# A change to a kernel

A Trainium2 kernel in raw Bass. Each change is traced through the code before it is run; then its result is given, and at the end why.

## The inputs

From the reference program:

~~~python
kernel_name = 'mk_hybrid_d1_jaxref_r4_ea9ce1'
~~~

The reference program's inputs, by name, type and shape:

~~~text
L0_attn_a_x: float32 [4, 1024, 512]
L0_attn_a_in_proj_w: float32 [2192, 512]
L0_attn_a_conv_w: float32 [1152, 4]
L0_attn_a_conv_b: float32 [1152]
L0_attn_a_dt_bias: float32 [16]
L0_attn_a_A_log: float32 [16]
L0_attn_a_D: float32 [16]
L0_attn_a_norm_w: float32 [1024]
L0_attn_a_out_proj_w: float32 [512, 1024]
L0_attn_b_in_proj_w: float32 [512, 2368]
L0_attn_b_conv_w: float32 [1280, 4]
L0_attn_b_conv_b: float32 [1280]
L0_attn_b_A_log: float32 [64]
L0_attn_b_D: float32 [64]
L0_attn_b_dt_bias: float32 [64]
L0_attn_b_norm_w: float32 [1024]
L0_attn_b_out_proj_w: float32 [1024, 512]
L0_ffn_in_gamma: float32 [512]
L0_ffn_in_beta: float32 [512]
L0_ffn_agg_w: float32 [512, 512]
L0_ffn_agg_b: float32 [512]
L0_ffn_pn_gamma: float32 [512]
L0_ffn_pn_beta: float32 [512]
L0_ffn_d1_w: float32 [512, 2048]
L0_ffn_d1_b: float32 [2048]
L0_ffn_d2_w: float32 [2048, 512]
L0_ffn_d2_b: float32 [512]
L0_ffn_bc_w: float32 [512, 512]
L0_ffn_bc_b: float32 [512]
L0_ffn_gate_w: float32 [512, 512]
L0_ffn_gate_b: float32 [512]
L0_ffn_out_gamma: float32 [512]
L0_ffn_out_beta: float32 [512]
~~~

## The kernel

This version passes the check below. Parts that the changes do not touch are left out, as marked.

~~~python
from contextlib import ExitStack
import concourse.bass as bass
from concourse import mybir
F32 = mybir.dt.float32
F32R = mybir.dt.float32r
BF16 = mybir.dt.bfloat16
ALU = mybir.AluOpType
ACT = mybir.ActivationFunctionType
P = 128
DM = 512
KD = DM // P
E = 1024
# ... lines 13 to 15 left out
SUP = 256
NSUP = TOK // SUP
SUP_PER_BATCH = SEQ // SUP
TAPS = 4
HALO = TAPS - 1
LN_EPS = 1e-5
FLOOR = -104.0
FREE = 2
# ... lines 24 to 36 left out
    for _ in range(count):
# ... lines 38 to 50 left out
        self.tag, self.H, self.HP, self.N = tag, heads, head_dim, state
# ... lines 52 to 56 left out
        self.rows = P
# ... lines 58 to 69 left out
def arenas(nc, ctx):
    words = {"w": KD * (2 * E + 2 * P + 64), "cv": 10 * SUP, "pre": 10 * (HALO + SUP), "z": KE * SUP, "x": 4 * DM}
    return {k: ctx.enter_context(nc.sbuf_tensor(f"shared_{k}", [P, n], F32)) for k, n in words.items()}
# ... lines 73 to 107 left out
class FirstNorm:
# ... lines 109 to 113 left out
    def on_vector(self, dve, link):
# ... lines 115 to 120 left out
        self.nc.vector.tensor_scalar(ln_v[:], mv[:, :, 1], LN_EPS, None, ALU.add).then_inc(self.var_ready, 1)
# ... lines 122 to 129 left out
class FirstGroup:
# ... lines 131 to 135 left out
    def on_vector(self, dve, link):
        stats, mv = self.norm["stats"], self.norm["mv"]
        dve.wait_ge(self.x_loaded, 16)
        for t in range(4):
            ins = self.nc.vector.bn_stats(stats[:, t, :], self.x_in[:, t, :])
        link(ins)
        for t in range(4):
            ins = self.nc.vector.bn_aggr(mv[:, t, :], stats[:, t, :])
        ins.then_inc(self.stats_ready, 1)
    def on_gpsimd(self, pool):
# ... lines 146 to 148 left out
        self.nc.gpsimd.tensor_scalar(v_in[:], mv[:, :, 1], LN_EPS, None, ALU.add).then_inc(self.scale_chain, 1)
# ... lines 150 to 153 left out
    def on_scalar(self, act):
        shift, r_in = self.norm["shift"], self.norm["r_in"]
        act.wait_ge(self.shift_ready, 1)
        for t in range(4):
            self.nc.scalar.activation(self.x_in[:, t, :], self.x_in[:, t, :], ACT.Identity, bias=shift[:, t:t + 1],
                                      scale=r_in[:, t:t + 1]).then_inc(self.x1_ready, 1)
def build_constants(nc, ctx, ffn_w, mixers, weights, arena, mixer_signals, x_src, warm_bank):
    def sb(name, shape, dt=F32):
        return ctx.enter_context(nc.sbuf_tensor(name, shape, dt))
    c = {}
    c["ident"] = sb("ident", [P, P])
    c["tri_le"] = sb("tri_le", [P, P])
    c["tri_gt"] = sb("tri_gt", [P, P])
    c["ones"] = sb("ones", [P, P])
# ... lines 168 to 174 left out
    c["of_head"] = sb("of_head", [P, 8])
    c["low_row"], c["sign_row"] = sb("low_row", [P, 1]), sb("sign_row", [P, 1])
    c["l_row"], c["s_row"] = sb("l_row", [P, 1]), sb("s_row", [P, 1])
# ... lines 178 to 190 left out
    made, built = (ctx.enter_context(nc.semaphore(n)) for n in ("const_made", "const_built"))
    first_norm = FirstNorm(nc, c, arena, mixers[0], mixer_signals)
    with nc.Block() as block:
        @block.sync
        def _(sp):
# ... lines 196 to 199 left out
        def _(act):
# ... lines 201 to 205 left out
        def _(pool):
            k = [0]
            def step(ins):
                ins.then_inc(made, 1)
                k[0] += 1
                pool.wait_ge(made, k[0])
# ... lines 212 to 236 left out
        def _(pe):
            pe.wait_ge(made, c["ident_steps"])
            keep_running(nc, warm_bank, c["ident"], 14)
        @block.vector
        def _(dve):
            dve.wait_ge(made, c["steps"])
            nc.vector.tensor_reduce(c["of_head"][:], hd[:].rearrange("p o e c -> p (o e) c"), mybir.AxisListType.X, ALU.add).then_inc(built, 1)
            nc.vector.tensor_reduce(c["low_row"][:], low[:].rearrange("p a b -> p (a b)"), mybir.AxisListType.X, ALU.add
                                    ).then_inc(built, 1)
            nc.vector.tensor_reduce(c["l_row"][:], lrow[:].rearrange("p a b -> p (a b)"), mybir.AxisListType.X, ALU.add
                                    ).then_inc(built, 1)
            nc.vector.tensor_reduce(c["quad_row"][:], c["ident"][:].rearrange("p (q e) -> p e q", e=32)[:, 0:1, :],
                                    mybir.AxisListType.X, ALU.add).then_inc(built, 1)
            dve.wait_ge(built, 4)
            nc.vector.tensor_scalar(c["sign_row"][:], c["low_row"][:], -2.0, 1.0, ALU.mult, ALU.add).then_inc(built, 1)
            nc.vector.tensor_scalar(c["s_row"][:], c["l_row"][:], -1.0, 1.0, ALU.mult, ALU.add).then_inc(built, 1)
            dve.wait_ge(built, 6)
            count = [6]
            def link(ins):
                count[0] += 1
                ins.then_inc(built, 1)
                dve.wait_ge(built, count[0])
            first_norm.on_vector(dve, link)
    return c
def mixer_phase(nc, sig, before, cfg, c, arena, later, psum, x_src, x_dst, w):
    H, HP, N, NS = cfg.H, cfg.HP, cfg.N, cfg.slots
# ... lines 263 to 271 stand in the diff
    ctx = ExitStack()
    with ctx:
        def sb(name, shape, dt=F32):
            return ctx.enter_context(nc.sbuf_tensor(f"{cfg.tag}_{name}", shape, dt))
        x_in, w_in = mixer_inputs(arena, cfg)
        w_out = sb("w_out", [P, KE, DM])
        conv_w, conv_b, norm_w, dt_bias, a_log, d_skip = (c["vectors"][cfg.tag][k] for k in (
# ... lines 279 to 285 stand in the diff
        xnT = sb("xnT", [P, KD, SUP])
        pre = cut(arena["pre"], 0, NB, HALO + SUP)
        cv = cut(arena["cv"], 0, NB, SUP)
        xs = sb("xs", [P, KE, SUP])
        bcs = sb("bcs", [P, 2, SUP])
        z_raw = cut(arena["z"], 0, KE, SUP)
        zs = sb("zs", [P, KE, SUP])
        raw, sp_e = sb("raw", [P, 2, H]), sb("sp_e", [P, 2, H])
        dt = sb("dt", [P, 2, H])
        a_step = sb("a_step", [P, 2, H])
# ... lines 296 to 308 stand in the diff
        state = sb("state", [P, E // 2]) if FOLD else sb("state", [P, E])
        e_fold = sb("e_fold", [P, 2, H // 2]) if FOLD else None
# ... lines 311 to 316 left out
        work, seg, ybank = psum["work"], psum["seg"], psum["y"]
# ... lines 318 to 341 left out
        xt_full = sig("xt_full")
        xt_ready = sig("xt_ready")
        bt_ready = sig("bt_ready")
        aa_ready = sig("aa_ready")
        xdt_done = sig("xdt_done")
        cs3_ready = sig("cs3_ready")
        hilo_ready = sig("hilo_ready")
# ... lines 349 to 354 stand in the diff
        kept = sig("kept")
        folded = sig("folded")
        y1_ready = sig("y1_ready")
        skip_done = sig("skip_done")
        y1x_ready = sig("y1x_ready")
        xw_ready = sig("xw_ready")
        dec_done = sig("dec_done")
        state_ready = sig("state_ready")
        seg_full = sig("seg_full")
        seg_taken = sig("seg_taken")
# ... lines 365 to 378 left out
        b_and_g = ["BG"] if FOLD else ["BT", "GT"]
        def state_steps(j):
            return [f"state{j}"] if FOLD else [f"state{j}a", f"state{j}b"]
        def head(prev, nxt):
# ... lines 383 to 420 left out
            return steps
        def unit_bank(p, k):
# ... lines 423 to 430 stand in the diff
            return (j * NS + s) % DECAYS
        def is_use(step):
            return not step.startswith(("seg", "ydiag", "ident", "xT"))
# ... lines 434 to 439 left out
        class Section:
# ... lines 441 to 445 left out
            def bank(self, name):
                return work[(self.parity + self.uses.index(name)) % 2]
        FIRST = len(pro_steps)
# ... lines 449 to 452 left out
        def first():
# ... lines 454 to 502 left out
        with nc.Block() as block:
            @block.sync
            def _(sp):
# ... lines 506 to 568 left out
            def _(pe):
                def project(dst, col, m):
                    for k in range(KD):
                        mm = nc.tensor.matmul(dst, w_in[:, k, col:col + m], xnT[:, k, :],
# ... lines 573 to 578 stand in the diff
                    return mm
                def use(name, sec):
# ... lines 581 to 587 left out
                    bank = sec.bank(name)
# ... lines 589 to 639 left out
                    elif name[:5] == "state":
                        j = int(name[5])
                        pe.wait_ge(xw_ready, FREE + 2 * i + j + 1)
# ... lines 643 to 667 left out
                def state_part(j, sec):
# ... lines 669 to 671 left out
                    for part in range(2):
                        cols = slice(part * 256, part * 256 + 256)
                        first = nc.tensor.matmul(sec.bank(f"yoff{j}a")[:, cols], bcs[0:N, 1, j * P:(j + 1) * P],
# ... lines 675 to 677 left out
                        second = nc.tensor.matmul(sec.bank(f"yoff{j}b")[:, cols], bcs[N:P, 0, j * P:(j + 1) * P],
                                                  state[N:P, cols], start=True, stop=True)
                    first.then_inc(work_full, 1)
                    second.then_inc(work_full, 1)
                def x_turn(i, k):
# ... lines 683 to 685 left out
                    if k == 0:
                        pe.wait_ge(seg_taken, FREE + 2 * i * NS)
                    for q in range(4):
                        mm = nc.tensor.transpose(x_bank(k)[:, q * P:(q + 1) * P],
                                                 xs[:, half * 4 + q, j * P:(j + 1) * P], ident[:])
                    mm.then_inc(xt_full, 1)
                def seg_unit(tile, p, xt_last=None):
                    pe.wait_ge(lhs_ready, tile + 1)
                    pe.wait_ge(rhs_ready[p // 2], tile + 1)
# ... lines 695 to 700 stand in the diff
                                              rhs[p // 2][r:r + 32, 4 * half:4 * half + 4, :].rearrange("p h l -> p (h l)"),
                                              start=True, stop=True)
                        if k % 2 == 1:
# ... lines 704 to 723 stand in the diff
                    pe.wait_ge(y1x_ready, FREE + tile + 1)
                    pe.wait_ge(yz_done, FREE + 2 * tile)
                    if not cfg.gate_first:
                        pe.wait_ge(sq_done, FREE + 2 * tile)
                    for b in range(KE):
                        mm = nc.tensor.matmul(ybank[:, b * P:(b + 1) * P], y1[:, b * P:(b + 1) * P], ident[:],
                                              start=(b % 4 == 0), stop=False, is_transpose=True,
                                              skip_group_check=True)
                    mm.then_inc(y1_added, 1)
                def run(sec, steps):
                    for name in steps:
# ... lines 735 to 743 left out
                        else:
# ... lines 745 to 748 left out
                            else:
                                if s == "0":
                                    pe.wait_ge(xdt_done, FREE + 2 * sec.i + j + 1)
# ... lines 752 to 767 left out
            def _(act):
                steps = Steps()
                def link(ins):
                    ins.then_inc(a_chain, 1)
# ... lines 772 to 781 left out
                def block_copy(sec, b):
# ... lines 783 to 786 left out
                    bank = sec.bank(f"blk{b}")
                    nc.scalar.copy(pre[0:m, b, HALO:], bank[0:m, 0:SUP])
                    nc.scalar.activation(cv[0:m, b, :], bank[0:m, 0:SUP], ACT.Identity, bias=conv_b[0:m, b:b + 1],
                                         scale=conv_w[0:m, b, TAPS - 1:TAPS]).then_inc(tap_ready, 1)
# ... lines 791 to 796 left out
                def silus(sec):
                    n = sec.n
                    act.wait_ge(conv_done, FREE + (n + 1) * NB)
                    act.wait_ge(xt_ready, FREE + 4 * n)
                    for j in range(2):
                        tokens = slice(j * P, (j + 1) * P)
                        nc.scalar.activation(xs[:, :, tokens], cv[:, 0:KE, tokens], ACT.Silu).then_inc(silu_done, 1)
                    act.wait_ge(y1_ready, FREE + 4 * n)
                    if FOLD:
                        nc.scalar.activation(bcs[:, 0, :], cv[:, KE, :], ACT.Silu)
                        nc.scalar.activation(bcs[0:N, 1, :], cv[N:P, KE, :], ACT.Silu).then_inc(silu_done, 1)
                    else:
                        nc.scalar.activation(bcs[:], cv[:, KE:NB, :], ACT.Silu).then_inc(silu_done, 1)
                def gate_silu(i):
                    act.wait_ge(yz_done, FREE + 4 * i)
                    act.wait_ge(z_ready, FREE + 6 * i + 6)
                    nc.scalar.activation(zs[:], z_raw[:], ACT.Silu, scale=cfg.gate_scale
                                         ).then_inc(zs_done, 1)
                    nc.scalar.preload_act_table_set(EXP_LN_TABLE)
                def xt_copy(sec, k):
                    j, half = divmod(k, 2)
                    act.wait_ge(xt_full, 4 * sec.i + k + 1)
# ... lines 819 to 824 stand in the diff
                    act.wait_ge(work_full, sec.full(b_and_g[0]))
                    act.wait_ge(state_ready, FREE + 4 * sec.i)
                    nc.scalar.copy(bt[:].rearrange("p j n -> p (j n)"), sec.bank(b_and_g[0])[:, 0:2 * N]
                                   ).then_inc(bt_ready, 1)
                def sums_exp(i):
                    act.wait_ge(cs3_ready, i + 1)
                    act.wait_ge(dec_done, FREE + 2 * i)
                    act.wait_ge(y1_ready, FREE + 4 * i)
                    nc.scalar.activation(e3[:], cs3[:], ACT.Exp).then_inc(e3_ready, 1)
                def slot_bound(sec, j, s):
# ... lines 835 to 846 stand in the diff
                        cols = slice(half * 4, half * 4 + 4)
                        act.wait_ge(yz_done, FREE + 2 * tile + half + 1)
                        if half == 0:
                            act.wait_ge(rs_ready, FREE + tile)
                        src = yz[:, cols, :] if cfg.gate_first else \
                            ybank[:, half * 512:(half + 1) * 512].rearrange("p (b t) -> p b t", b=4)
                        nc.scalar.activation(sq[:, cols, :], src, ACT.Square).then_inc(sq_done, 1)
                def out_rsqrt(tile):
# ... lines 855 to 857 left out
                    nc.scalar.activation(rr[:], rr[:], ACT.Exp, scale=-0.5).then_inc(r1_ready, 1)
# ... lines 859 to 1020 left out
            def _(dve):
                steps = Steps()
                def link(ins):
                    ins.then_inc(v_chain, 1)
                    dve.wait_ge(v_chain, steps.next())
                def norm_stats(n):
# ... lines 1027 to 1032 left out
                    nc.vector.tensor_scalar(ln_v[:], mv[:, :, 1], LN_EPS, None, ALU.add).then_inc(var_ready, 1)
# ... lines 1034 to 1039 left out
                def dt_raw(sec):
                    dve.wait_ge(work_full, sec.full("dt"))
                    nc.vector.tensor_tensor(raw[:], sec.bank("dt")[:, 0:2 * H].rearrange("p (j h) -> p j h", j=2),
                                            dt_bias[:].unsqueeze(1).to_broadcast([P, 2, H]), ALU.add
                                            ).then_inc(raw_ready, 1)
                    dve.wait_ge(raw_ready, FREE + sec.n + 1)
                    nc.vector.scalar_tensor_tensor(out=sp_e[:], in0=raw[:], scalar=-1.0, in1=raw[:],
# ... lines 1047 to 1052 stand in the diff
                                                 ALU.mult))
                    link(nc.vector.tensor_scalar(a_step[:], a_step[:], -1.0, FLOOR, ALU.mult, ALU.max))
                    link(nc.vector.tensor_tensor(a_step[:], a_step[:], a_high[:].unsqueeze(1).to_broadcast([P, 2, H]),
                                                 ALU.mult))
                def conv_blocks(sec, group):
                    dve.wait_ge(tap_ready, FREE + sec.n * NB + group[-1] + 1)
                    for t in range(HALO):
                        for b in group:
                            m = cfg.blocks[b][1]
                            ins = nc.vector.scalar_tensor_tensor(
                                out=cv[0:m, b, :], in0=pre[0:m, b, t:t + SUP], scalar=conv_w[0:m, b, t:t + 1],
                                in1=cv[0:m, b, :], op0=ALU.mult, op1=ALU.add)
                            if t == HALO - 1:
                                ins.then_inc(conv_done, 1)
                            else:
                                ins.then_inc(v_chain, 1)
# ... lines 1069 to 1077 left out
                def keep_column(sec):
                    n = sec.n
                    dve.wait_ge(kept, FREE + n)
                    k = c["keep"][:, n:n + 1] if isinstance(n, int) else c["keep"][:, bass.ds(n, 1)]
                    nc.vector.tensor_scalar(kcol[:], ones[:, 0:1], k, None, ALU.mult).then_inc(kcol_ready, 1)
                def next_decays(sec):
                    n = sec.n
                    dve.wait_ge(hilo_ready, FREE + 2 * n)
                    steps4 = a_step[:].rearrange("p j (g e) -> p (j g) e", e=8).unsqueeze(2).to_broadcast(
                        [P, 2 * NS, 2, 8])
                    for d in range(ND):
                        rows4 = aa[:, d].rearrange("p j g a e -> p (j g) a e")
                        nc.vector.tensor_scalar(rows4[:, :, 0:2, :], steps4, FLOOR, None, ALU.max)
                        ins = nc.vector.tensor_scalar(rows4[:, :, 2:4, :], steps4, FLOOR, -1.0, ALU.max, ALU.mult)
                    ins.then_inc(aa_ready, 1)
                def make_xdt(sec, j):
# ... lines 1094 to 1110 stand in the diff
                def sums(sec):
                    dve.wait_ge(work_full, sec.full("sums"))
                    dve.wait_ge(e3_ready, FREE + sec.n)
                    nc.vector.tensor_copy(cs3[:].rearrange("p a j h -> p (a j h)"), sec.bank("sums")[:, 0:6 * H]
                                          ).then_inc(cs3_ready, 1)
                def masked_gt(sec):
                    dve.wait_ge(work_full, sec.full(b_and_g[-1]))
# ... lines 1118 to 1125 stand in the diff
                    sums_of = sec.bank(f"small{j}")[0:R, 0:NSET * P]
                    flat = [t[0:R].rearrange("p k l -> p (k l)") for t in (hi, parts)]
                    link(nc.vector.tensor_scalar(flat[0], sums_of, c["sign_row"][0:R], None, ALU.mult))
                    nc.vector.scalar_tensor_tensor(out=flat[1], in0=sums_of, scalar=c["low_row"][0:R],
                                                   in1=flat[0].bitcast(F32), op0=ALU.mult, op1=ALU.add
                                                   ).then_inc(hilo_ready, 1)
                def exponent_sides(tile):
                    flat = [t[0:R].rearrange("p k l -> p (k l)") for t in (parts, l_side)]
                    dve.wait_ge(hilo_ready, FREE + tile + 1)
# ... lines 1135 to 1145 stand in the diff
                    for q in range(2):
                        name = f"yoff{j}" + "ab"[q]
                        dve.wait_ge(work_full, sec.full(name))
                        if q == 0:
                            if j == 0:
                                dve.wait_ge(kept, FREE + sec.i + 1)
                            dve.wait_ge(e3_ready, FREE + sec.i + 1)
                            dve.wait_ge(y1_added, FREE + tile)
                        hh = H // 2
                        nc.vector.tensor_tensor(y1[:, q * 512:(q + 1) * 512].rearrange("p (h q) -> p h q", h=hh),
                                                sec.bank(name)[:, :].rearrange("p (h q) -> p h q", h=hh),
                                                e3[:, 0, j, q * hh:(q + 1) * hh].unsqueeze(2).to_broadcast([P, hh, HP]),
                                                ALU.mult).then_inc(y1_ready, 1)
                def slot_mult(sec, j, s):
                    tile = 2 * sec.i + j
# ... lines 1161 to 1168 stand in the diff
                    dve.wait_ge(dec_done, FREE + tile + 1)
                    if FOLD:
                        dve.wait_ge(work_full, sec.full(f"state{j}"))
                        nc.vector.tensor_tensor(state[:], state[:], sec.bank(f"state{j}")[:, :], ALU.add
# ... lines 1173 to 1180 left out
                def gate(sec, j, halves=(0, 1)):
# ... lines 1182 to 1184 left out
                    for half in halves:
                        dve.wait_ge(ydiag_done, FREE + 2 + tile * NS + (half + 1) * (NS // 2))
                        cols = slice(half * 4, half * 4 + 4)
                        nc.vector.tensor_tensor(yz[:, cols, :],
                                                ybank[:, half * 512:(half + 1) * 512].rearrange("p (b t) -> p b t", b=4),
                                                zs[:, cols, j * P:(j + 1) * P], ALU.mult).then_inc(yz_done, 1)
                def square_sums(sec, name):
                    dve.wait_ge(work_full, sec.full(name))
                    nc.vector.tensor_copy(rs[:], sec.bank(name)[:, 0:P]).then_inc(rs_ready, 1)
# ... lines 1194 to 1200 left out
                def out_add(sec, name, i, j):
                    dve.wait_ge(res_loaded[j], 16 * i + 16)
                    dve.wait_ge(work_full, sec.full(name))
                    nc.vector.scalar_tensor_tensor(out=x_res[:, j, :], in0=sec.bank(name)[:, :], scalar=rr[:],
                                                   in1=x_res[:, j, :], op0=ALU.mult, op1=ALU.add
                                                   ).then_inc(out_done, 1)
                def norm_into_w_out():
                    dve.wait_ge(out_loaded, 16)
                    dve.wait_ge(c["norm_loaded"][cfg.tag], 16)
                    for k in range(KE):
                        ins = nc.vector.tensor_scalar(w_out[:, k, :], w_out[:, k, :], norm_w[:, k:k + 1], None, ALU.mult)
                    ins.then_inc(w_out_ready, 1)
                def supertile(sec, prev, nxt):
                    i = sec.i
                    masked_gt(sec)
                    make_xdt(sec, 0)
                    if prev:
                        square_sums(sec, "prs")
                    from_state(sec, 0)
                    if prev:
                        rms_var(sec, "prt")
                    make_xdt(sec, 1)
                    slot_mult(sec, 0, 0)
                    if prev:
                        out_scale(2 * i - 1)
                    slot_mult(sec, 0, 1)
                    if prev:
                        out_add(sec, "pout", i - 1, 1)
# ... lines 1229 to 1350 left out
                nc.vector.memset(xdt[:], 0.0)
# ... lines 1352 to 1355 left out
                halo(sec)
                norm_stats(1)
# ... lines 1358 to 1363 stand in the diff
                per = 2 + 3 + 3 + 2 + 2 * NB + 4
                with dve.Fori(0, NSUP - 3) as r:
# ... lines 1366 to 1376 left out
                out_add(sec, "pout", NSUP - 1, 1)
            @block.gpsimd
# ... lines 1379 to 1387 stand in the diff
                def tile_steps(i, j, ln=None):
                    tile = 2 * i + j
                    if NSET == 2:
                        second_rhs(tile)
                    pool.wait_ge(e3_ready, FREE + i + 1)
                    if j == 0:
                        pool.wait_ge(kcol_ready, i + 1)
                        nc.gpsimd.tensor_tensor(e3[:, 0:3:2, 0, :], e3[:, 0:3:2, 0, :],
# ... lines 1396 to 1401 stand in the diff
                                rows, heads = slice(q * N, (q + 1) * N), slice(q * H // 2, (q + 1) * H // 2)
                                one = ones[rows, 0:H].rearrange("p (j h) -> p j h", j=2)
                                ins = nc.gpsimd.tensor_tensor(e_fold[rows], e3[rows, 2, :, heads], one, ALU.mult)
                            ins.then_inc(folded, 1)
                            pool.wait_ge(folded, FREE + i + 1)
                    pool.wait_ge(xt_ready, FREE + 4 * i + 2 * j + 2)
                    nc.gpsimd.tensor_tensor(skip[:].rearrange("p (h q) -> p h q", h=H),
                                            xt[:, j, :].rearrange("p (h q) -> p h q", h=H),
                                            d_skip[:].unsqueeze(2).to_broadcast([P, H, HP]), ALU.mult
                                            ).then_inc(skip_done, 1)
# ... lines 1412 to 1427 stand in the diff
                    pool.wait_ge(xw_ready, FREE + tile + 1)
                    by_head = state[:].rearrange("p (h q) -> p h q", q=HP)
                    decays = e_fold[:, j, :] if FOLD else e3[:, 2, j, :]
                    nc.gpsimd.tensor_tensor(by_head, by_head,
                                            decays.unsqueeze(2).to_broadcast([P, H // 2 if FOLD else H, HP]), ALU.mult
# ... lines 1433 to 1440 stand in the diff
                tile_steps(0, 1, ln=None if NP > 1 else 2)
                with pool.Fori(0, NSUP - 3) as r:
# ... lines 1443 to 1448 left out
def ffn_phase(nc, sig, before, tag, c, arena, following, psum, x_src, x_dst, w):
# ... lines 1450 to 1455 left out
    GT = NT * P
# ... lines 1457 to 1461 left out
    PLACES = ("mean", "var", "d1", "hid", "d2", "col")
    FIRST = (1, 1, 1)
    PRODUCTS = [(1, 3, 1, 1, 1, 1), (0, 1, 1, 1, 2, 1), (0, 1, 1, 1, 2, 1), (1, 3, 1, 1, 2, 1)]
# ... lines 1465 to 1471 left out
    with ctx:
        def sb(name, shape, dt=F32):
            return ctx.enter_context(nc.sbuf_tensor(f"{tag}_{name}", shape, dt))
# ... lines 1475 to 1503 left out
        seg, ybank, work = psum["seg"], psum["y"], psum["work"]
# ... lines 1505 to 1533 left out
        with nc.Block() as block:
            @block.sync
            def _(sp):
# ... lines 1537 to 1578 left out
            def _(pe):
# ... lines 1580 to 1598 left out
                made = [0]
# ... lines 1600 to 1698 left out
            def _(act):
                def norm(n, t):
# ... lines 1701 to 1704 left out
                    nc.scalar.activation(x1[:, t, :], x_in[n % 2][:, t, :], ACT.Identity, bias=shift[:, t:t + 1],
                                         scale=r_in[:, t:t + 1]).then_inc(x1_ready, 1)
# ... lines 1707 to 1721 left out
                def keep_logits(step, places):
                    first = sum(FIRST) + sum(map(sum, PRODUCTS[:step])) + sum(PRODUCTS[step][:PLACES.index(places[0])])
                    past = first + sum(PRODUCTS[step][PLACES.index(x)] for x in places)
# ... lines 1725 to 1971 left out
def build(nc, out, **a):
# ... lines 1973 to 1981 left out
    with ExitStack() as ctx:
        psum = {
            "work": [ctx.enter_context(nc.psum_tensor(f"work{k}", [P, 512], F32)) for k in range(2)],
            "seg": [ctx.enter_context(nc.psum_tensor(f"seg{k}", [P, 1024], F32)) for k in range(2)],
            "y": ctx.enter_context(nc.psum_tensor("y", [P, 1024], F32)),
# ... lines 1987 to 2021 left out
~~~

## The check

Each version is built for the chip and then run in the instruction-level simulator with its race detector on. The run must end, and the outputs must be finite and agree with the reference within bounds. A version can fail by a data race, a semaphore race, a deadlock, NaN or inf, wrong values, a read of memory that it has not written, or a refusal by the build. The simulator fills memory that was never written with NaN and refuses most reads of bytes that still belong to an earlier tile.

## Change 1, to the kernel above

~~~diff
--- before.py
+++ after.py
@@ -263,9 +263,12 @@
     NB = len(cfg.blocks)
     NSET, R, ND = cfg.sets, cfg.rows, cfg.copies
     FOLD = 2 * N == P
-    PADDED = HP < 32
+    PAIRED = HP < 32
     DECAYS, NP = 4, NS // 2
     GCOL = 2 * N if FOLD else 0
+    HALF = P // 2
+    WIDE = P + HALF if PAIRED else P
+    SLOT = 4 * WIDE if PAIRED else 8 * P
     ident, tri_le, tri_gt, ones = c["ident"], c["tri_le"], c["tri_gt"], c["ones"]
     xs_src = x_src.rearrange("(s j p) d -> s p j d", p=P, j=2)
     tile_src, tile_dst = (x.rearrange("(t p) d -> t p d", p=P) for x in (x_src, x_dst))
@@ -279,7 +282,9 @@
             "conv_w", "conv_b", "norm_w", "dt_bias", "A_log", "D"))
         small_loaded = c["vectors_loaded"][cfg.tag]
         a_low, a_high = sb("a_low", [P, H]), sb("a_high", [P, H])
-        lhs, rhs = sb("lhs", [P, 2, P], F32R), [sb(f"rhs{k}", [P, 8, P], F32R) for k in range(2)]
+        RHS = 4 if PAIRED else 8
+        lhs = sb("lhs", [P, NSET, 2, P], F32R) if PAIRED else sb("lhs", [P, NSET, P], F32R)
+        rhs = [sb(f"rhs{k}", [P, RHS, P], F32R) for k in range(NSET)]
         x_res = sb("x_res", [P, 2, DM])
         stats, mv, ln_v, ln_r = (c["norm"][k] for k in ("stats", "mv", "ln_v", "ln_r"))
         xn = cut(arena["x"], 2 * DM, 2, DM)
@@ -296,13 +301,18 @@
         aa = sb("aa", [P, ND, 2, NS, 4, 8])
         xt = sb("xt", [P, 2, E])
         bt = sb("bt", [P, 2, N])
-        xdt = sb("xdt", [P, 2, H // 2, 48]) if PADDED else sb("xdt", [P, 2, H, HP])
+        xdt = sb("xdt", [P, 2, 2, H // 2, 32]) if PAIRED else sb("xdt", [P, 2, H, HP])
+        dte = sb("dte", [P, 2, H]) if PAIRED else None
+        if PAIRED:
+            tri_pair, of_pair = sb("tri_pair", [P, WIDE]), sb("of_pair", [P, 4])
+            odd_even, by_two = sb("odd_even", [P, 2]), sb("by_two", [P, 2, 2])
+            s_side, l_rows = sb("s_side", [P, 2]), sb("l_rows", [P, 2])
         cs3 = sb("cs3", [P, 3, 2, H])
         e3 = sb("e3", [P, 3, 2, H])
-        gt = sb("gt", [P, 2, P])
+        gt = sb("gt", [P, 2, WIDE])
         hi = sb("hi", [P, NSET, P], F32R)
         parts, l_side = sb("parts", [P, NSET, P]), sb("l_side", [P, NSET, P])
-        decay = sb("decay", [P, DECAYS, 8, P])
+        decay = sb("decay", [P, DECAYS, SLOT])
         y1 = sb("y1", [P, E])
         skip = sb("skip", [P, E])
         xw = sb("xw", [P, E])
@@ -349,6 +359,7 @@
         gt_ready = sig("gt_ready")
         l_side_ready = sig("l_side_ready")
         rhs_ready = [sig("rhs0_ready"), sig("rhs1_ready")]
+        pair_made, dte_ready = sig("pair_made"), sig("dte_ready")
         lhs_ready = sig("lhs_ready")
         e3_ready = sig("e3_ready")
         kcol_ready = sig("kcol_ready")
@@ -423,8 +434,11 @@
             if ND > 1:
                 return k // 2, k % 2, 32 * (2 * (k % 2) + k // 2)
             return 4 * (p // 2) + k, p % 2, 32 * k
+        def pair_half(p, k):
+            return (p + k) % 2
         def x_bank(k):
             return seg[k // 2][:, (k % 2) * 512:(k % 2 + 1) * 512]
+        PAIR_STEPS = 11
         Z_ORDER = ["z0a", "z0b", "z1", "z2", "zza", "zzb"]
         Z_BLOCKS = {"z0a": (0,), "z0b": (1,), "z1": (2, 3), "z2": (4, 5), "zza": (6,), "zzb": (7,)}
         def slot_buffer(j, s):
@@ -573,6 +587,18 @@
                                               start=(k == 0), stop=(k == KD - 1))
                     return mm
                 def b_times_c(bank):
+                    if PAIRED:
+                        for j in range(2):
+                            first, second = (slice(j * P + c * HALF, j * P + (c + 1) * HALF) for c in range(2))
+                            for o in range(2):
+                                rows = slice(o * HALF, (o + 1) * HALF)
+                                nc.tensor.matmul(bank[rows, j * WIDE:j * WIDE + P], bcs[0:N, 0, first],
+                                                 bcs[0:N, 1, j * P:(j + 1) * P], start=True, stop=True)
+                            for o in range(2):
+                                rows = slice(o * HALF, (o + 1) * HALF)
+                                mm = nc.tensor.matmul(bank[rows, j * WIDE + P:(j + 1) * WIDE], bcs[0:N, 0, second],
+                                                      bcs[0:N, 1, second], start=True, stop=True)
+                        return mm
                     for j in range(2):
                         mm = nc.tensor.matmul(bank[:, GCOL + j * P:GCOL + (j + 1) * P], bcs[0:N, 0, j * P:(j + 1) * P],
                                               bcs[0:N, 1, j * P:(j + 1) * P], start=True, stop=True)
@@ -695,6 +721,20 @@
                     pe.wait_ge(seg_taken, FREE + tile * NS + 2 * p)
                     if xt_last is not None:
                         pe.wait_ge(xt_ready, FREE + 4 * xt_last + 4)
+                        if PAIRED:
+                            pe.wait_ge(xdt_done, FREE + 2 * xt_last + 1)
+                    if PAIRED:
+                        for c in range(2):
+                            cols, past = slice(c * P, c * HALF + P), slice(c * HALF, P)
+                            for k in range(4):
+                                r, first = 32 * k, 2 * pair_half(p, k)
+                                mm = nc.tensor.matmul(
+                                    x_bank(k)[:, 0:2 * WIDE].rearrange("p (e l) -> p e l", e=2)[:, :, cols],
+                                    lhs[r:r + 32, p // 2, c, :], rhs[p // 2][r:r + 32, first:first + 2, past],
+                                    start=True, stop=True)
+                                if c == 1 and k % 2 == 1:
+                                    mm.then_inc(seg_full, 1)
+                        return
                     for k in range(4):
                         slot, half, r = unit_bank(p, k)
                         mm = nc.tensor.matmul(seg[k // 2][:, (k % 2) * 512:(k % 2 + 1) * 512], lhs[r:r + 32, p // 2, :],
@@ -704,20 +744,25 @@
                             mm.then_inc(seg_full, 1)
                 def ydiag_slot(tile, j, s):
                     pe.wait_ge(m_ready, FREE + tile * NS + s + 1)
-                    if PADDED:
-                        for e in range(2):
-                            slot, odd, _ = unit_bank(s // 2, 2 * (s % 2) + e)
-                            for q in range(4):
-                                mm = nc.tensor.matmul(ybank[32 * q:32 * q + 32, slot * P:(slot + 1) * P],
-                                                      xdt[:, j, 4 * slot + q, 16 * odd:16 * odd + 32],
-                                                      decay[:, slot_buffer(j, s), 4 * e + q, :],
-                                                      start=False, stop=True, skip_group_check=True)
+                    d = decay[:, slot_buffer(j, s)]
+                    if PAIRED:
+                        for c in range(2):
+                            for e in range(2):
+                                k = 2 * (s % 2) + e
+                                slot = unit_bank(s // 2, k)[0]
+                                for pair in range(2):
+                                    q = 2 * pair_half(s // 2, k) + pair
+                                    at = (2 * e + pair) * WIDE
+                                    mm = nc.tensor.matmul(ybank[32 * q:32 * q + 32, slot * P + c * HALF:(slot + 1) * P],
+                                                          xdt[:, j, c, 4 * slot + q, :],
+                                                          d[:, at + c * P:at + P + c * HALF],
+                                                          start=False, stop=True, skip_group_check=True)
                     else:
                         for b in range(4):
                             for q in range(2):
                                 mm = nc.tensor.matmul(ybank[64 * q:64 * q + 64, (4 * s + b) * P:(4 * s + b + 1) * P],
                                                       xdt[:, j, 8 * s + 2 * b + q, :],
-                                                      decay[:, slot_buffer(j, s), 4 * q + b, :],
+                                                      d[:, (4 * q + b) * P:(4 * q + b + 1) * P],
                                                       start=False, stop=True, skip_group_check=True)
                     mm.then_inc(ydiag_done, 1)
                 def ident_add(tile):
@@ -819,6 +864,8 @@
                     if k == 0:
                         act.wait_ge(skip_done, FREE + 2 * sec.i)
                         act.wait_ge(xdt_done, FREE + 2 * sec.i)
+                        if PAIRED:
+                            act.wait_ge(xw_ready, FREE + 2 * sec.i)
                     nc.scalar.copy(xt[:, j, half * 512:(half + 1) * 512], x_bank(k)
                                    ).then_inc(xt_ready, 1)
                 def bt_copy(sec):
@@ -835,12 +882,15 @@
                     tile = 2 * sec.i + j
                     act.wait_ge(seg_full, tile * NS + s + 1)
                     act.wait_ge(ydiag_done, FREE + 2 + tile * NS + s - 3)
-                    nc.scalar.activation(decay[:, slot_buffer(j, s)].rearrange("p h l -> p (h l)"),
-                                         seg[s % 2][:, :], ACT.Relu, scale=-1.0).then_inc(seg_taken, 1)
+                    d, src = decay[:, slot_buffer(j, s)], seg[s % 2][:, :]
+                    if PAIRED:
+                        d = d.rearrange("p (h l) -> p h l", h=2)
+                        src = src.rearrange("p (h l) -> p h l", h=2)[:, :, 0:2 * WIDE]
+                    nc.scalar.activation(d, src, ACT.Relu, scale=-1.0).then_inc(seg_taken, 1)
                 def slot_exp(sec, j, s):
                     tile = 2 * sec.i + j
                     act.wait_ge(seg_taken, FREE + tile * NS + s + 1)
-                    d = decay[:, slot_buffer(j, s)].rearrange("p h l -> p (h l)")
+                    d = decay[:, slot_buffer(j, s)]
                     nc.scalar.activation(d, d, ACT.Exp, scale=-1.0).then_inc(exp_done, 1)
                 def square(tile, halves=(0, 1)):
                     for half in halves:
@@ -1047,6 +1097,8 @@
                                                    op0=ALU.mult, op1=ALU.min).then_inc(nabs_ready, 1)
                 def dt_finish(sec):
                     dve.wait_ge(sp_ready, sec.n + 1)
+                    if PAIRED:
+                        dve.wait_ge(dte_ready, FREE + sec.n)
                     link(nc.vector.scalar_tensor_tensor(out=dt[:], in0=raw[:], scalar=0.0, in1=sp_e[:],
                                                         op0=ALU.max, op1=ALU.add))
                     link(nc.vector.tensor_tensor(a_step[:], dt[:], a_low[:].unsqueeze(1).to_broadcast([P, 2, H]),
@@ -1094,17 +1146,21 @@
                     i = sec.i
                     if j == 0:
                         dve.wait_ge(ydiag_done, FREE + 2 + 2 * i * NS)
-                        dve.wait_ge(xw_ready, FREE + 2 * i)
-                    dve.wait_ge(xt_ready, FREE + 4 * i + 2 * j + 2)
-                    if PADDED:
-                        xt4 = xt[:, j, :].rearrange("p (h o q) -> p h o q", o=2, q=HP)
+                        if not PAIRED:
+                            dve.wait_ge(xw_ready, FREE + 2 * i)
+                    if PAIRED:
+                        dve.wait_ge(xt_ready, FREE + 4 * i + 2 * j + 2)
+                        xt4 = (xt[:, j, :] if j else seg[0][:, :]).rearrange("p (h o q) -> p h o q", o=2, q=HP)
                         dt4 = dt[:, j, :].rearrange("p (h o) -> p h o", o=2)
-                        for odd in range(2):
-                            ins = nc.vector.tensor_tensor(xdt[:, j, :, 32 * odd:32 * odd + HP], xt4[:, :, odd, :],
-                                                          dt4[:, :, odd:odd + 1].to_broadcast([P, H // 2, HP]),
-                                                          ALU.mult)
+                        for o in range(2):
+                            for c in range(2):
+                                tokens = slice(c * HALF, (c + 1) * HALF)
+                                ins = nc.vector.tensor_tensor(
+                                    xdt[o * HALF:(o + 1) * HALF, j, c, :, HP * o:HP * o + HP], xt4[tokens, :, o, :],
+                                    dt4[tokens, :, o:o + 1].to_broadcast([HALF, H // 2, HP]), ALU.mult)
                         ins.then_inc(xdt_done, 1)
                     else:
+                        dve.wait_ge(xt_ready, FREE + 4 * i + 2 * j + 2)
                         nc.vector.tensor_tensor(xdt[:, j], xt[:, j, :].rearrange("p (h q) -> p h q", h=H),
                                                 dt[:, j, :].unsqueeze(2).to_broadcast([P, H, HP]), ALU.mult
                                                 ).then_inc(xdt_done, 1)
@@ -1118,8 +1174,9 @@
                     if FOLD:
                         dve.wait_ge(bt_ready, FREE + sec.i + 1)
                     dve.wait_ge(m_ready, FREE + 2 * sec.i * NS)
-                    nc.vector.tensor_tensor(gt[:], sec.bank(b_and_g[-1])[:, GCOL:GCOL + 2 * P].rearrange("p (j l) -> p j l", j=2),
-                                            tri_le[:].unsqueeze(1).to_broadcast([P, 2, P]), ALU.mult
+                    mask = tri_pair if PAIRED else tri_le
+                    nc.vector.tensor_tensor(gt[:], sec.bank(b_and_g[-1])[:, GCOL:GCOL + 2 * WIDE].rearrange("p (j l) -> p j l", j=2),
+                                            mask[:].unsqueeze(1).to_broadcast([P, 2, WIDE]), ALU.mult
                                             ).then_inc(gt_ready, 1)
                 def small_sums(sec, j):
                     dve.wait_ge(work_full, sec.full(f"small{j}"))
@@ -1135,11 +1192,19 @@
                     dve.wait_ge(exp_done, FREE + tile * NS)
                     nc.vector.tensor_scalar(flat[1], flat[0], c["l_row"][0:R], c["s_row"][0:R], ALU.mult, ALU.add
                                             ).then_inc(l_side_ready, 1)
-                    nc.vector.tensor_scalar(lhs[0:R, 0:NSET, :].rearrange("p k l -> p (k l)"), flat[0],
-                                            c["s_row"][0:R], c["l_row"][0:R], ALU.mult, ALU.add).then_inc(lhs_ready, 1)
+                    if PAIRED:
+                        by_chunk = parts[:].rearrange("p k (c s) -> p k c s", c=2)
+                        for o in range(2):
+                            ins = nc.vector.tensor_scalar(lhs[:, :, :, o * HALF:(o + 1) * HALF], by_chunk,
+                                                          s_side[:, o:o + 1], l_rows[:, o:o + 1], ALU.mult, ALU.add)
+                        ins.then_inc(lhs_ready, 1)
+                    else:
+                        nc.vector.tensor_scalar(lhs[0:R, 0:NSET, :].rearrange("p k l -> p (k l)"), flat[0],
+                                                c["s_row"][0:R], c["l_row"][0:R], ALU.mult, ALU.add).then_inc(lhs_ready, 1)
                     dve.wait_ge(l_side_ready, tile + 1)
-                    nc.vector.tensor_tensor(rhs[0][0:R], l_side[0:R, 0].unsqueeze(1).to_broadcast([R, 8, P]),
-                                            c["of_head"][0:R].unsqueeze(2).to_broadcast([R, 8, P]), ALU.mult
+                    of = of_pair if PAIRED else c["of_head"]
+                    nc.vector.tensor_tensor(rhs[0][0:R], l_side[0:R, 0].unsqueeze(1).to_broadcast([R, RHS, P]),
+                                            of[0:R].unsqueeze(2).to_broadcast([R, RHS, P]), ALU.mult
                                             ).then_inc(rhs_ready[0], 1)
                 def from_state(sec, j):
                     tile = 2 * sec.i + j
@@ -1161,8 +1226,8 @@
                     dve.wait_ge(exp_done, FREE + tile * NS + s + 1)
                     if s == 0 and j == 0:
                         dve.wait_ge(gt_ready, sec.i + 1)
-                    d = decay[:, slot_buffer(j, s)]
-                    nc.vector.tensor_tensor(d, d, gt[:, j].unsqueeze(1).to_broadcast([P, 8, P]), ALU.mult
+                    d = decay[:, slot_buffer(j, s)].rearrange("p (h l) -> p h l", l=WIDE)
+                    nc.vector.tensor_tensor(d, d, gt[:, j].unsqueeze(1).to_broadcast([P, SLOT // WIDE, WIDE]), ALU.mult
                                             ).then_inc(m_ready, 1)
                 def state_add(sec, j):
                     tile = 2 * sec.i + j
@@ -1358,6 +1423,8 @@
                 norm_apply(1)
                 sums(sec)
                 small_sums(sec, 0)
+                if PAIRED:
+                    dve.wait_ge(pair_made, PAIR_STEPS)
                 exponent_sides(0)
                 supertile(first(), False, True)
                 base = steps.section(0)
@@ -1379,9 +1446,26 @@
             def _(pool):
                 def second_rhs(tile):
                     pool.wait_ge(l_side_ready, tile + 1)
-                    nc.gpsimd.tensor_tensor(rhs[1][:], l_side[:, 1].unsqueeze(1).to_broadcast([P, 8, P]),
-                                            c["of_head"][:].unsqueeze(2).to_broadcast([P, 8, P]), ALU.mult
+                    nc.gpsimd.tensor_tensor(rhs[1][:], l_side[:, 1].unsqueeze(1).to_broadcast([P, 4, P]),
+                                            of_pair[:].unsqueeze(2).to_broadcast([P, 4, P]), ALU.mult
                                             ).then_inc(rhs_ready[1], 1)
+                def pair_constants():
+                    count = [0]
+                    def made(ins):
+                        count[0] += 1
+                        ins.then_inc(pair_made, 1)
+                        pool.wait_ge(pair_made, count[0])
+                    lower, upper = slice(0, HALF), slice(HALF, P)
+                    for rows, at, src in ((lower, 0, tri_le[lower, 0:HALF]), (lower, HALF, tri_le[lower, HALF:P]),
+                                          (lower, P, tri_le[lower, 0:HALF]), (upper, 0, tri_le[upper, HALF:P]),
+                                          (upper, HALF, ones[upper, 0:HALF]), (upper, P, tri_le[upper, HALF:P])):
+                        made(nc.gpsimd.tensor_tensor(tri_pair[rows, at:at + HALF], src, ones[rows, 0:HALF], ALU.mult))
+                    head = c["of_head"][:].rearrange("p (o a b) -> p o a b", o=2, a=2)
+                    made(nc.gpsimd.tensor_tensor(of_pair[:], c["of_head"][:, 0:4], c["of_head"][:, 4:8], ALU.add))
+                    made(nc.gpsimd.tensor_tensor(by_two[:], head[:, :, 0, :], head[:, :, 1, :], ALU.add))
+                    made(nc.gpsimd.tensor_tensor(odd_even[:], by_two[:, :, 0], by_two[:, :, 1], ALU.add))
+                    made(nc.gpsimd.tensor_tensor(s_side[:], odd_even[:], c["s_row"][:].to_broadcast([P, 2]), ALU.mult))
+                    made(nc.gpsimd.tensor_tensor(l_rows[:], odd_even[:], c["l_row"][:].to_broadcast([P, 2]), ALU.mult))
                 def norm_rsqrt(m):
                     pool.wait_ge(var_ready, m + 1)
                     nc.gpsimd.tensor_tensor(ln_r[:], ln_v[:], c["root"][:], ALU.pow).then_inc(r0_ready, 1)
@@ -1396,6 +1480,8 @@
                                                 kcol[:].unsqueeze(2).to_broadcast([P, 2, H]), ALU.mult
                                                 ).then_inc(kept, 1)
                         pool.wait_ge(kept, FREE + i + 1)
+                        if PAIRED:
+                            nc.gpsimd.tensor_tensor(dte[:], dt[:], e3[:, 1], ALU.mult).then_inc(dte_ready, 1)
                         if FOLD:
                             pool.wait_ge(dec_done, FREE + tile)
                             for q in range(2):
@@ -1412,16 +1498,15 @@
                     pool.wait_ge(y1_ready, FREE + 2 * tile + 2)
                     pool.wait_ge(skip_done, FREE + tile + 1)
                     nc.gpsimd.tensor_tensor(y1[:], y1[:], skip[:], ALU.add).then_inc(y1x_ready, 1)
-                    pool.wait_ge(xdt_done, FREE + tile + 1)
                     pool.wait_ge(state_ready, FREE + 2 * tile)
-                    if PADDED:
-                        xw4 = xw[:].rearrange("p (h o q) -> p h o q", o=2, q=HP)
-                        e4 = e3[:, 1, j, :].rearrange("p (h o) -> p h o", o=2)
-                        for odd in range(2):
-                            ins = nc.gpsimd.tensor_tensor(xw4[:, :, odd, :], xdt[:, j, :, 32 * odd:32 * odd + HP],
-                                                          e4[:, :, odd:odd + 1].to_broadcast([P, H // 2, HP]), ALU.mult)
-                        ins.then_inc(xw_ready, 1)
+                    if PAIRED:
+                        pool.wait_ge(dte_ready, FREE + i + 1)
+                        nc.gpsimd.tensor_tensor(xw[:].rearrange("p (h q) -> p h q", h=H),
+                                                xt[:, j, :].rearrange("p (h q) -> p h q", h=H),
+                                                dte[:, j, :].unsqueeze(2).to_broadcast([P, H, HP]), ALU.mult
+                                                ).then_inc(xw_ready, 1)
                     else:
+                        pool.wait_ge(xdt_done, FREE + tile + 1)
                         nc.gpsimd.tensor_tensor(xw[:].rearrange("p (h q) -> p h q", h=H), xdt[:, j],
                                                 e3[:, 1, j, :].unsqueeze(2).to_broadcast([P, H, HP]), ALU.mult
                                                 ).then_inc(xw_ready, 1)
@@ -1433,8 +1518,10 @@
                                             ).then_inc(dec_done, 1)
                     if ln is not None:
                         norm_rsqrt(ln)
-                for s in (skip_done, y1x_ready, dec_done, kept, xw_ready, folded):
+                for s in (skip_done, y1x_ready, dec_done, kept, xw_ready, folded, dte_ready):
                     pool.sem_inc(s, FREE)
+                if PAIRED:
+                    pair_constants()
                 norm_rsqrt(1)
                 pool.wait_ge(small_loaded, 16 * 5)
                 tile_steps(0, 0, ln=2 if NP > 1 else None)
~~~

### Trace

1. Hunks in order.
   - Constants: `PADDED` becomes `PAIRED`; `WIDE`=192 and `SLOT`=768 when paired, else 128 and 1024.
   - SBUF: `lhs`, `rhs`, `xdt`, `gt`, `decay` reshaped; new `dte`, `tri_pair`, `of_pair`, `odd_even`, `by_two`, `s_side`, `l_rows`.
   - Semaphores `pair_made`, `dte_ready`; helper `pair_half`; `PAIR_STEPS`=11.
   - PE: `b_times_c`, `seg_unit`, `ydiag_slot` get paired forms; `seg_unit` gains a wait on `xdt_done`.
   - ACT: `xt_copy` gains a wait on `xw_ready`; `slot_bound` reads 2x384 columns.
   - DVE: `dt_finish` waits `dte_ready`; `make_xdt` reads `seg[0]` for j=0 and loses the `xw_ready` wait; the mask, `lhs`, `rhs` and `slot_mult` change shape; one wait on `pair_made`.
   - Pool: `second_rhs`, `pair_constants`, `dte`, `xw` from `xt`.

2. Shapes, paired case: HP=16 fits H=64, NS=8, NP=4. The arena word count `2 * E + 2 * P + 64` fits 64 heads with N=128, so FOLD false and GCOL=0. This matters because paired `b_times_c` writes `bank[rows, j*WIDE:...]` without GCOL while `masked_gt` reads from `GCOL`. With GCOL=0 they agree, and 2*192=384 columns fit a 512-column bank. The configuration lines are left out, so this is inferred from the arena size.

3. Space, per partition in bytes, paired: `rhs` 8192 to 4096, `lhs` 1024 to 2048, `xdt` 12288 to 16384, `decay` 16384 to 12288, `gt` 1024 to 1536, `tri_pair` 768, `dte` 512, a few small ones. The net is a decrease.

4. Do the head pairs agree between `of_pair` and `xdt`? `of_pair` adds columns a and a+4 of `of_head`; `xdt` pairs adjacent heads 2h, 2h+1. Column order of `of_head` comes from `hd[:].rearrange("p o e c -> p (o e) c")`. The old unpaired `ydiag_slot` multiplies head `8*s+2*b+q` by decay column `4*q+b`, so column 4o+a means head 2a+o. Then `of_pair[a]` is both heads of pair a. `odd_even[o]` sums columns 4o..4o+3, the heads of parity o. Correct.

5. `seg_unit`, p=0, k=1: `r`=32, `first`=2*pair_half(0,1)=2, so pairs 2 and 3. c=0 writes columns 0:128 of each 192-wide piece; c=1 writes `slice(128, 192)` from `past`=64:128. Output and moving shapes are both [2,128], then [2,64]. `lhs[..., c, o*64+s]` holds parity-o rows for token 64c+s; multiplied by the pair column it leaves one head's terms. p=1, k=1 gives pairs 0 and 1, so every pair appears once. p=3 uses `rhs[1]`, in range for NSET=2.

6. Does the c=1 `start=True` destroy c=0's data? The Trainium skill's PSUM page says `first_mm` clears bits over the bank, not data, and nothing accumulates here. Row tile k always writes bank k, so two row tiles do not meet in one bank. `seg_full` rises at c=1, k=1 and k=3: two per unit, as slots s=2p and 2p+1 expect. The skill's TensorE page has matmuls completing in program order, so k=0 is covered.

7. `slot_bound` takes 384 of each 512 columns, giving `decay` pieces at (2e+pair)*192, the `at` used by `ydiag_slot`. For c=1 the moving slice is at+128:at+192, 64 columns, into `slot*P+64:(slot+1)*P`. Stationary rows o*64+s hold token 64c+s; the columns of the wrong parity are zero from `memset(xdt[:], 0.0)`. The memset pattern has four free dimensions, within the 4-D pattern. Blocks 0..3 finish after s=0..3, matching `gate`.

8. GT and mask: both row halves get the same 64-token chunk through column tiles 0 and 64, with outputs in disjoint quadrants. The mask's lower rows take the `tri_le` triangle, the next block, the triangle; upper rows take `tri_le[upper, HALF:P]`, ones, the triangle again. Consistent with s<=l.

9. `make_xdt` j=0 reads `seg[0]`, banks k=0,1. It waits `xt_ready` at FREE+4i+2, so the transposes and ACT's copies of both are over; ACT's remaining copies into `xt` read only `seg[1]`. Who overwrites `seg[0]`? `seg_unit`, behind `xdt_done` FREE+2*xt_last+1, which j=0 raises. For i=0 that is 3. In SBUF mode (j=1) `xt4[tokens]` and `dt4[tokens]` start in the same quadrant. Outputs shift by 64 partitions, a legal start.

10. Can that wait close a cycle? DVE runs `masked_gt(sec)`, `make_xdt(sec, 0)`, and only later `slot_mult(sec, 0, 0)`, so the mult is not ahead. `make_xdt` also needs all earlier `ydiag_done`, and `masked_gt` needs the GT matmul. If PE issued the first seg unit of a supertile before GT or before the last earlier ydiag, it would hang. The step lists are left out, so this stays open. What is printed does not contradict a safe order: `small_sums` and `exponent_sides` precede `masked_gt` on DVE, leaving PE natural work for GT before `lhs_ready`.

11. `dte`: Pool reads `dt` and `e3[:, 1]` after `e3_ready`, which follows `dt` through `a_step` and the sums. `dt_finish(n)` waits FREE+n: 2 at n=0 (Pool's `sem_inc`), 3 at n=1 after dte of 0. `from_state(n,0)` waits `kept` before a later `dt_finish`, so Pool has reached that point. `sums_exp` overwrites `e3` only after `dec_done`, whose instruction waited `xw_ready`, which waited `dte_ready`. The next write of `dte` also follows that wait.

12. `xw` now reads `xt`; Pool's `xt_ready` wait at 4i+2j+2 stands before skip, and the new ACT wait on `xw_ready` FREE+2i protects the refill. The `xw_ready` wait removed from `make_xdt` goes with the read of `xdt` that `xw` no longer makes. PE's ydiag is its only remaining reader, covered by `ydiag_done`.

13. `pair_constants`: six mask pieces and five sums are 11 increments, equal to `PAIR_STEPS`, each waited on by Pool. DVE waits before `exponent_sides(0)`; `of_pair` is read by Pool itself. Inputs come from an earlier block, built by Pool and DVE there. The Trainium skill does not say what closes a block, but SBUF tensors are reused across phases on the same footing.

14. Names: local `c` in `seg_unit`, `ydiag_slot` and `make_xdt` hides the constants dict only where the dict is not used. Unpaired: NSET=1 looks consistent with NP=1, `rhs[0]` only, and `second_rhs` is skipped.

15. No fault is established. The riskiest access is DVE's read of `seg[0]`, closed by `pe.wait_ge(xdt_done, FREE + 2 * xt_last + 1)`; the remaining doubt is a hang through that same wait in unseen PE order. The forecast is a pass.

Verdict before the run: it passes the check (chance of passing: 77 in 100).

### Result

The version passed the check. It also gave the right result on a Trainium2 chip.

## Why change 1 passed

A near version failed with a data race:

~~~text
PsumBankConflict: PSUM bank conflict (core 0): DVE READ(seg0) and the earlier Activation READ(seg0) both use PSUM bank 2, partitions 0-31, and nothing orders them: the earlier instruction is Activation instruction #1037 and engine DVE is only synchronized with Activation instructions through #1036.
Prior Instruction I-7562 : ACT TensorCopy wait:S[m_xw_ready]>=2 out=[dt.float32@b_xt_set:[[2048, 128], [1, 512]]] in=[dt.float32@seg0_set:[[1024, 128], [1, 512]]]  update:S[m_xt_ready]++1
[cut]
~~~

From that version to this one:

~~~diff
--- before.py
+++ after.py
@@ -723,5 +723,5 @@
                         pe.wait_ge(xt_ready, FREE + 4 * xt_last + 4)
                         if PAIRED:
-                            pe.wait_ge(xdt_done, FREE + 2 * xt_last + 2)
+                            pe.wait_ge(xdt_done, FREE + 2 * xt_last + 1)
                     if PAIRED:
                         for c in range(2):
@@ -864,8 +864,7 @@
                     if k == 0:
                         act.wait_ge(skip_done, FREE + 2 * sec.i)
+                        act.wait_ge(xdt_done, FREE + 2 * sec.i)
                         if PAIRED:
                             act.wait_ge(xw_ready, FREE + 2 * sec.i)
-                        else:
-                            act.wait_ge(xdt_done, FREE + 2 * sec.i)
                     nc.scalar.copy(xt[:, j, half * 512:(half + 1) * 512], x_bank(k)
                                    ).then_inc(xt_ready, 1)
@@ -1151,6 +1150,6 @@
                             dve.wait_ge(xw_ready, FREE + 2 * i)
                     if PAIRED:
-                        dve.wait_ge(xt_full, 4 * i + 2 * j + 2)
-                        xt4 = seg[j][:, :].rearrange("p (h o q) -> p h o q", o=2, q=HP)
+                        dve.wait_ge(xt_ready, FREE + 4 * i + 2 * j + 2)
+                        xt4 = (xt[:, j, :] if j else seg[0][:, :]).rearrange("p (h o q) -> p h o q", o=2, q=HP)
                         dt4 = dt[:, j, :].rearrange("p (h o) -> p h o", o=2)
                         for o in range(2):
@@ -1281,6 +1280,4 @@
                     masked_gt(sec)
                     make_xdt(sec, 0)
-                    if PAIRED:
-                        make_xdt(sec, 1)
                     if prev:
                         square_sums(sec, "prs")
@@ -1288,6 +1285,5 @@
                     if prev:
                         rms_var(sec, "prt")
-                    if not PAIRED:
-                        make_xdt(sec, 1)
+                    make_xdt(sec, 1)
                     slot_mult(sec, 0, 0)
                     if prev:
~~~

The change could most easily have broken in `make_xdt`. For j=0 the Vector engine now reads `seg[0]`, the PSUM banks that ScalarE copies into `xt`. `dve.wait_ge(xt_ready, FREE + 4 * i + 2 * j + 2)` keeps this right. At i=0, j=0 it waits for 4, so both copies of `x_bank(0)` and `x_bank(1)` are complete, and ScalarE goes on to `seg[1]`. For j=1 the source is `xt` in SBUF.

The near version waited on `xt_full` instead and read `seg[j]`. That count says only that TensorE's transposes are done; the copy out of the same bank could still be running. The message names this pair: the Vector read of `seg0` against the ScalarE copy to `b_xt_set`, both in bank 2, partitions 0-31. The copy's `m_xw_ready>=2` fits the k=0 copy at i=0.

The rule comes from the message and the PSUM page alike: two engines may not use one bank and quadrant at once, reads against reads included. The page measured the error on trn2, so the near version would likely be harmed on a chip too (not run).

The later overwrite of `seg[0]` is held by `pe.wait_ge(xdt_done, FREE + 2 * xt_last + 1)`, which the j=0 product satisfies.

The trace in hindsight. The forecast was right. Step 9 decided it: it saw that the `xt_ready` wait puts ScalarE's copies before the Vector read, though it treated this as a matter of completion and did not name the read-against-read bank rule. Step 15 named the Vector read of `seg[0]` as the riskiest access, but credited only the wait against the later overwrite; the near version broke at the wait before that same read.

Step 12 is false in "`xt_ready` wait at 4i+2j+2": the code has `FREE + 4 * i + 2 * j + 2`, which is 4 at i=0, j=0, not 2. Its conclusion stands. Step 13's "five sums" are three sums and two products (`s_side` and `l_rows` use `ALU.mult`); its count of 11 is right.

Step 2 inferred the paired sizes from the arena, step 14 guessed the unpaired ones, and steps 10 and 11 rested partly on left-out orders. The run settles step 10's open hang for these inputs, and that paired GCOL and the mask agree.

To carry over. When a Vector instruction is moved to read a PSUM bank that ScalarE is also copying out, check that the two reads are ordered, as here by a wait for the copy's own completion count and not only for the matmul's, because two reads of one bank and quadrant by two engines conflict when nothing orders them.
